# A change to a kernel

A Trainium2 kernel in Tile. Each change is traced through the code before it is run; then its result is given, and at the end why.

## The inputs

From the reference program:

~~~python
kernel_name = 'mk_macaron_d2_jaxref_r4_8c5c6d'
~~~

The reference program's inputs, by name, type and shape:

~~~text
L0_attn_x: float32 [8, 512, 256]
L0_attn_wq: float32 [256, 256]
L0_attn_wk: float32 [256, 256]
L0_attn_wv: float32 [256, 256]
L0_attn_in_proj_w: float32 [768, 256]
L0_attn_in_proj_b: float32 [768]
L0_attn_out_w: float32 [256, 256]
L0_attn_out_b: float32 [256]
L0_ffn_Wg: float32 [256, 8]
L0_ffn_W1: float32 [8, 256, 1024]
L0_ffn_b1: float32 [8, 1024]
L0_ffn_W2: float32 [8, 1024, 256]
L0_ffn_b2: float32 [8, 256]
L1_attn_w_q: float32 [16, 256, 64]
L1_attn_w_k: float32 [16, 256, 64]
L1_attn_w_v: float32 [16, 256, 64]
L1_attn_w_o: float32 [1024, 256]
L1_ffn_gate_w: float32 [16, 256]
L1_ffn_w1: float32 [16, 256, 128]
L1_ffn_w2: float32 [16, 128, 256]
L1_ffn_w3: float32 [16, 256, 128]
L1_ffn_ws1: float32 [256, 256]
L1_ffn_ws2: float32 [256, 256]
L1_ffn_ws3: float32 [256, 256]
~~~

## The kernel

This version passes the check below. Parts that the changes do not touch are left out, as marked.

~~~python
from contextlib import ExitStack
import numpy as np
import concourse.bass as bass
import concourse.tile as tile
from concourse import mybir
from concourse.masks import make_identity
F32 = mybir.dt.float32
BF16 = mybir.dt.bfloat16
I32 = mybir.dt.int32
AF = mybir.ActivationFunctionType
ALU = mybir.AluOpType
AX = mybir.AxisListType
# ... lines 13 to 16 left out
B, S, D = 8, 512, 256
NT = B * S
TT = NT // P
DC = D // P
QT = S // P
# ... lines 22 to 28 left out
NEG = -1.0e30
# ... lines 30 to 33 left out
CH = 512
def bc(ap, axis, n):
    shape = list(ap.shape)
    shape.insert(axis, n)
    return ap.unsqueeze(axis).to_broadcast(shape)
def slot_tiles(t):
    return (t * P * TOPK + E1 * (P - 1)) // P
class Kernel:
    def __init__(self, ctx, tc, w):
# ... lines 43 to 48 left out
        self.x = resid.tile([P, TT, D], F32, name="x")
        x_in = w["x"].rearrange("(t p) d -> p t d", p=P)
        for g in range(TT // QT):
# ... lines 52 to 70 left out
        self.bands = const.tile([P, 2, TT // 2], F32, name="bands")
        nc.vector.tensor_copy(self.bands, iota_i[:, 0:TT].rearrange("p (j c) -> p c j", c=2))
# ... lines 73 to 110 left out
    def clear(self, zero, part, parts):
        for t in PARTS:
            rows = self.slots_d[t].rearrange("(j p) d -> p j d", p=P)
            a, b = slot_tiles(t) * part // parts, slot_tiles(t) * (part + 1) // parts
            self.nc.sync.dma_start(out=rows[:, a:b, :], in_=bc(zero, 1, b - a))
    def ln_tiles(self, pool):
        return pool.tile([P, TT, 2], F32, name="mv"), pool.tile([P, TT], F32, name="rstd")
    def ln_stats(self, pool):
        stats = self.ln_tiles(pool)
        for t in range(0, TT, 8):
            self.ln_range(pool, stats, t, 8)
        return stats
    def ln_range(self, pool, stats, t0, n):
        for t in range(t0, t0 + n):
            self.ln_mean(pool, stats, t)
        self.ln_rest(pool, stats, t0, n, self.ln_root(pool, stats, t0, n))
# ... lines 127 to 130 left out
    def ln_root(self, pool, stats, t0, n):
        y = pool.tile([P, n], F32, name=f"y{n}", bufs=2)
        self.nc.vector.tensor_scalar(y, stats[0][:, t0 : t0 + n, 1], EPS, None, ALU.add)
        self.nc.scalar.activation(y, y, AF.Sqrt)
        return y
    def ln_guess(self, pool, stats, t0, n):
# ... lines 137 to 140 left out
        nc.vector.tensor_scalar(v, stats[0][:, t0 : t0 + n, 1], EPS, None, ALU.add)
# ... lines 142 to 145 left out
        for i in range(3):
# ... lines 147 to 149 left out
            new = stats[1][:, t0 : t0 + n] if i == 2 else small("y", bufs=2)
            nc.vector.scalar_tensor_tensor(new, u, 1.5, y, ALU.add, ALU.mult)
            y = new
    def ln_rest(self, pool, stats, t0, n, y):
        nc = self.nc
        mv, rstd = stats
        ts = slice(t0, t0 + n)
        nc.vector.reciprocal(y, y)
# ... lines 158 to 162 left out
    def ln_apply(self, stats, g, xn, xnT, psum, tag, bufs):
        nc = self.nc
        mv, rstd = stats
        for i in range(QT):
            t = g * QT + i
            nc.vector.tensor_scalar(
                xn[:, i, :], self.x[:, t, :], mv[:, t, 0:1], rstd[:, t : t + 1],
                ALU.subtract, ALU.mult,
            )
        for c in range(DC):
            tp = psum.tile([P, CH], F32, name="tp", tag=tag, bufs=bufs)
            for i in range(QT):
                nc.tensor.transpose(tp[:, i * P : i * P + P], xn[:, i, c * P : c * P + P], self.ident)
            self.evict(xnT[:, c, :], tp, c)
    def evict(self, out, in_, n):
        if n % 2:
            self.nc.scalar.copy(out, in_)
        else:
            self.nc.vector.tensor_copy(out, in_)
    def ffn0(self, n, front):
        with ExitStack() as ctx:
            E = mybir.EngineType
            with self.tc.manual_schedule(engines={E.PE, E.DVE, E.Activation, E.Pool}):
                self._ffn0(ctx, n, front)
    def _ffn0(self, ctx, n, front):
        nc, tc, w = self.nc, self.tc, self.w
        pool = ctx.enter_context(tc.tile_pool(name=f"f0_{n}", bufs=1))
        work = ctx.enter_context(tc.tile_pool(name=f"f0w_{n}", bufs=2))
        psum = ctx.enter_context(tc.tile_pool(name=f"f0p_{n}", bufs=2, space=PSUM))
        WD = D + E0
        xn_d, acc_d = front.xn_d, front.acc_d
        acc_rows = acc_d.rearrange("(t p) d -> p t d", p=P)
        J = TT // 2
        b1 = pool.tile([P, E0, FC], F32, name="b1")
        nc.sync.dma_start(out=b1, in_=w["b1"].rearrange("p (e c) -> p e c", e=E0))
        def weights(e):
            w1 = work.tile([P, DC, FF], F32, name="w1")
            nc.sync.dma_start(out=w1, in_=w["W1"][e].rearrange("(c p) f -> p c f", p=P))
            w2 = work.tile([P, FC, D], F32, name="w2")
# ... lines 202 to 217 stand in the diff
                if g % 2 == 0:
                    front.moments(g + 1, min(2, TT // QT - 1 - g))
                front.columns(g, 0, bank)
                front.columns(g, 1, bank)
                if g + 1 < TT // QT:
                    front.rows(g + 1)
                front.thin(g, bank)
# ... lines 225 to 236 stand in the diff
        b2 = pool.tile([P, E0, D], F32, name="b2")
        nc.sync.dma_start(
            out=b2.rearrange("p e d -> p (e d)"),
            in_=w["b2"].rearrange("e d -> (e d)").unsqueeze(0).to_broadcast([P, E0 * D]),
        )
        M = 15
        sp = psum.tile([P, 2, P], F32, name="sp", tag="tp")
        for c in range(2):
            nc.tensor.transpose(sp[:, c, :], s[:, c].rearrange("p e j -> p (e j)"), self.ident)
        bits = sp.rearrange("p c k -> p (c k)").bitcast(I32)
        high_i = pool.tile([P, D], I32, name="high_i")
        nc.vector.tensor_scalar(high_i, bits, M, None, ALU.arith_shift_right)
        high = pool.tile([P, D], F32, name="high")
        nc.vector.tensor_copy(high, high_i)
        low_i = pool.tile([P, D], I32, name="low_i")
        low = pool.tile([P, D], F32, name="low")
        junk = pool.tile([P, D], F32, name="junk")
        other = pool.tile([P, D], F32, name="other")
        def total(out, weights, r):
            nc.tensor.matmul(out, lhsT=weights, rhs=r, start=True, stop=True)
        def search(vals, between):
            at, found = self.marks[:, 0, :], None
            for b in range(ROUNDS):
                size = float((DIGITS + 1) ** (ROUNDS - 1 - b))
                r = work.tile([P, COUNTED], BF16, name="r", bufs=2)
                ra = work.tile([P, DIGITS - COUNTED], BF16, name="ra", bufs=2)
                for j in range(COUNTED, DIGITS):
                    nc.scalar.activation(
                        other, vals, AF.Sign, bias=at[:, j : j + 1], scale=-1.0,
                        accum_out=ra[:, j - COUNTED : j - COUNTED + 1],
# ... lines 267 to 275 left out
                if b == 0:
                    between()
# ... lines 278 to 335 left out
        shape = [P, 2, E0, J]
        pos_i = pool.tile(shape, I32, name="pos_i")
        nc.vector.tensor_scalar(pos_i, pp, -1.0, None, ALU.add)
        part_i = pool.tile(shape, I32, name="part_i")
        nc.vector.tensor_scalar(part_i, pos_i, 7, None, ALU.arith_shift_right)
        hi = pool.tile(shape, F32, name="hi")
        nc.vector.tensor_copy(hi, part_i)
        part_j = pool.tile(shape, I32, name="part_j")
        nc.vector.tensor_scalar(part_j, pos_i, P - 1, None, ALU.bitwise_and)
        lo = pool.tile(shape, BF16, name="lo")
# ... lines 346 to 350 left out
        for i in range(2):
            t = pool.tile([P, 2, J, SW], BF16, name=f"two{i}")
            nc.gpsimd.memset(t, 0.0)
            twos.append(t)
        def indices(e):
# ... lines 356 to 365 left out
            for k in range(4):
# ... lines 367 to 371 left out
                los.append(lot)
# ... lines 373 to 408 left out
                tp = psum.tile([P, CH], F32, name="tp", tag="tp")
# ... lines 410 to 472 left out
    def attn0(self, front):
        E = mybir.EngineType
        with ExitStack() as ctx, self.tc.manual_schedule(engines={E.PE, E.DVE, E.Activation, E.Pool}):
            self._attn0(ctx, front)
    def _attn0(self, ctx, front):
        nc, tc, w = self.nc, self.tc, self.w
        pool = ctx.enter_context(tc.tile_pool(name="a0", bufs=1))
        work = ctx.enter_context(tc.tile_pool(name="a0w", bufs=2))
        psum = ctx.enter_context(tc.tile_pool(name="a0p", bufs=1, space=PSUM))
        NC = H0 // 4
        N = B * NC
        PAIRS = N // 2
        STEPS = 5
# ... lines 486 to 509 left out
        maskT = work.tile([P, CH], F32, name="raw")[:, :P]
# ... lines 511 to 520 left out
        for i in range(4):
            t = pool.tile([P, QT, 4, 32], F32, name=f"top{i}")
            nc.gpsimd.memset(t, 0.0)
            tops.append(t)
        wide = []
        for i in range(6):
# ... lines 527 to 530 left out
            wide.append((q, k))
        values = []
        for i in range(2):
            t = pool.tile([P, QT, H0, 32], F32, name=f"value{i}")
            nc.gpsimd.memset(t, 1.0)
            values.append(t)
        stats = self.ln_tiles(pool)
        seq, chunk = {}, {}
        def bank(shape, name):
            return psum.tile(shape, F32, name=name, tag="m", bufs=2)
        def normal(b):
            mv, rstd = stats
            st = seq[b] = {}
            xn = st["xn"] = work.tile([P, QT, D], F32, name="xn", bufs=1)
            st["xnT"] = work.tile([P, DC, CH], F32, name="xnT", bufs=1)
            for i in range(QT):
                t = b * QT + i
                nc.vector.tensor_scalar(
                    xn[:, i, :], self.x[:, t, :], mv[:, t, 0:1], rstd[:, t : t + 1],
                    ALU.subtract, ALU.mult,
                )
            rows = self.x[:, b * QT : b * QT + QT, :]
            nc.gpsimd.tensor_tensor(rows, rows, bc(bo, 1, QT), ALU.add)
        def turned(b, c):
            st = seq[b]
            tp = bank([P, CH], "tp")
            for i in range(QT):
                nc.tensor.transpose(tp[:, i * P : i * P + P], st["xn"][:, i, c * P : c * P + P], self.ident)
            nc.scalar.copy(st["xnT"][:, c, :], tp)
        def rope(b, n, c):
            st = seq[b]
            pp = bank([P, CH], "pp")
            for k in range(DC):
                nc.tensor.matmul(
                    pp, lhsT=first[n][:, k, c * P : c * P + P], rhs=st["xnT"][:, k, :],
                    start=(k == 0), stop=(k == DC - 1),
                )
            raw = work.tile([P, CH], F32, name="raw")
            nc.scalar.copy(raw, pp)
            xc = work.tile([P, CH], F32, name=f"xc{c}", bufs=1)
            nc.gpsimd.tensor_tensor(xc, raw, cos, ALU.mult)
            xs = work.tile([P, CH], F32, name=f"xs{c}", bufs=1)
            nc.gpsimd.tensor_tensor(xs, raw, sin, ALU.mult)
# ... lines 574 to 579 left out
        def value(b, half):
# ... lines 581 to 589 left out
            nc.scalar.copy(
                values[b % 2][:, 2 * half : 2 * half + 2, :, :HD0], pp.rearrange("p i (h d) -> p i h d", h=H0)
            )
        def sides(b, m, a):
# ... lines 594 to 601 left out
            nc.scalar.activation(
                t, pq, AF.Identity, bias=bqk[:, a, m : m + 1], scale=(1.0 / HD0**0.5, 1.0)[a]
# ... lines 604 to 612 left out
        def side(b, half):
# ... lines 614 to 619 left out
            nc.scalar.copy(oT, tp)
# ... lines 621 to 630 left out
        def top(p, i):
            a, b = 2 * p, 2 * p + 1
            segments = ([(a, 3)], [(a, 2), (a, 0)], [(a, 1), (b, 1)], [(b, 3)], [(b, 2), (b, 0)])[i]
            sps = [psum.tile([P, 2, CH], F32, name="sp", tag="s", bufs=3) for _ in range(2)]
            at, places = 0, []
            for n, qt in segments:
# ... lines 637 to 644 left out
                places.append((n, qt, at, wd))
                at += wd
            for h in range(4):
                for n, qt, at, wd in places:
                    junk = work.tile([P, CH], BF16, name="junk", bufs=1)
                    nc.vector.tensor_tensor_reduce(
                        out=junk[:, :wd], in0=sps[h // 2][:, h % 2, at : at + wd], in1=mask[:, S - wd :],
                        scale=1.0, scalar=NEG, op0=ALU.add, op1=ALU.max,
# ... lines 653 to 662 left out
        def exps(p, i):
            a, b = 2 * p, 2 * p + 1
            segments = ([(a, 0)], [(a, 1), (a, 3)], [(a, 2), (b, 2)], [(b, 0)], [(b, 1), (b, 3)])[i]
            sts = [psum.tile([P, 2, CH], F32, name="st", tag="s", bufs=3) for _ in range(2)]
# ... lines 667 to 687 left out
            for u in range(2):
                nc.scalar.activation(ex[:, 2 * u : 2 * u + 2, :at], sts[u][:, :, :at], AF.Exp)
        def products(n):
            b, c = divmod(n, NC)
            z = bank([P, CH], "z")
            for kt in range(QT):
                for h in range(4):
                    nc.tensor.matmul(
                        z[32 * h : 32 * h + 32, kt * P :], lhsT=values[b % 2][:, kt, 4 * c + h, :],
                        rhs=chunk[n]["ex", kt][:, h, :], start=(kt == 0), stop=(kt == QT - 1),
                    )
            zs = chunk[n]["zs"] = work.tile([P, CH], F32, name="zs", bufs=1)
            nc.scalar.copy(zs, z)
        def divide(n):
            b, c = divmod(n, NC)
            if c == 0:
                seq[b]["o"] = work.tile([P, QT, D], F32, name="o")
            tp = bank([P, CH], "tpz")
            for qt in range(QT):
                nc.tensor.transpose(
                    tp[:, qt * P : qt * P + P], chunk[n]["zs"][:, qt * P : qt * P + P], self.ident
                )
            tz = work.tile([P, QT, 4, 32], F32, name="tz", bufs=1)
            nc.scalar.copy(tz.rearrange("p q h d -> p (q h d)"), tp)
            rec = work.tile([P, QT, 4], F32, name="rec", bufs=3)
            nc.vector.reciprocal(rec, tz[:, :, :, HD0])
            nc.gpsimd.tensor_tensor(
                seq[b]["o"][:, :, 4 * c * HD0 : 4 * (c + 1) * HD0].rearrange("p q (h d) -> p q h d", h=4),
                tz[:, :, :, :HD0], bc(rec, 3, HD0), ALU.mult,
            )
        def strip():
            return bank([P, CH], "strip")
# ... lines 720 to 726 stand in the diff
        nc.vector.tensor_copy(bvw, bc(bv, 2, P))
        bp = bank([P, D], "bp")
        for c in range(DC):
            nc.tensor.matmul(bp, lhsT=bvw[:, c, :], rhs=wo[:, c, :], start=(c == 0), stop=(c == DC - 1))
        nc.vector.tensor_tensor(bo, bo, bp, ALU.add)
        normal(0)
        for c in range(DC):
            turned(0, c)
        for n in (1, 0):
            for c in range(DC):
                rope(0, n, c)
        self.ln_range(pool, stats, 8, 8)
        for c in range(DC):
            rope(0, 2, c)
        normal(1)
        for c in range(DC):
            turned(1, c)
        for a in (1, 0):
            sides(0, 0, a)
        self.ln_range(pool, stats, 16, 8)
        self.ln_range(pool, stats, 24, 8)
        begin = [
            lambda: sides(0, 1, 1), lambda: sides(0, 1, 0), lambda: value(0, 0), lambda: rope(1, 0, 0),
            lambda: rope(1, 0, 1),
        ]
        for i in range(STEPS):
            top(0, i)
            begin[i]()
            if i == 3:
                lower(0)
        for p in range(PAIRS):
            b, odd = divmod(p, 2)
            a, c = 2 * p, 2 * p + 1
            later = b + 1 < B
            slots = [[[], []] for _ in range(STEPS)]
            def put(i, s, what, *args, when=True):
                if when:
                    slots[i][s].append(lambda: what(*args))
            put(0, 1, lower, c)
            put(1, 0, products, a - 1, when=p > 0)
            put(2, 0, divide, a - 1, when=p > 0)
            put(3, 1, products, a)
            put(4, 0, lower, a + 2, when=p + 1 < PAIRS)
            put(4, 1, divide, a)
            if not odd:
                put(0, 0, rope, b + 1, 1, 0, when=later)
                put(0, 1, rope, b + 1, 1, 1, when=later)
                put(1, 1, value, b, 1)
                put(2, 0, rope, b + 1, 2, 0, when=later)
                put(2, 1, sides, b + 1, 0, 0, when=later)
                put(3, 0, sides, b + 1, 0, 1, when=later)
                put(4, 0, rope, b + 1, 2, 1, when=later)
                put(4, 1, side, b - 1, 0, when=b > 0)
            else:
                put(0, 0, out, b - 1, 0, when=b > 0)
                put(0, 1, side, b - 1, 1, when=b > 0)
                put(0, 1, sides, b + 1, 1, 0, when=later)
                put(1, 1, out, b - 1, 1, when=b > 0)
                put(2, 0, sides, b + 1, 1, 1, when=later)
                put(1, 1, normal, b + 2, when=b + 2 < B)
                put(2, 1, turned, b + 2, 0, when=b + 2 < B)
                put(2, 1, turned, b + 2, 1, when=b + 2 < B)
                put(3, 0, value, b + 1, 0, when=later)
                put(4, 0, rope, b + 2, 0, 0, when=b + 2 < B)
                put(4, 1, rope, b + 2, 0, 1, when=b + 2 < B)
            if odd and b > 0:
                put(2, 0, front.means, b - 1, 0)
                put(3, 0, front.means, b - 1, 2)
# ... lines 795 to 819 stand in the diff
        got = []
        for i, name in enumerate(("w_v", "w_q", "w_k", "w_o")):
            v = t[:, i, :].rearrange("p (c o) -> p c o", c=DC if i < 3 else H1 * DK1 // P)
            nc.sync.dma_start(out=v, in_=w[name].rearrange("(c p) o -> p c o", p=P))
            got.append(v)
        return got
    def attn1(self, weights, one, after):
        with ExitStack() as ctx:
            E = mybir.EngineType
            with self.tc.manual_schedule(engines={E.PE, E.DVE, E.Activation, E.Pool}):
                self._attn1(ctx, weights, one, after)
    def _attn1(self, ctx, weights, one, after):
        nc, tc, w = self.nc, self.tc, self.w
        pool = ctx.enter_context(tc.tile_pool(name="a1", bufs=1, reuse_waits="tile"))
        work = ctx.enter_context(tc.tile_pool(name="a1w", bufs=2, reuse_waits="tile"))
        psum = ctx.enter_context(tc.tile_pool(name="a1p", bufs=1, space=PSUM, reuse_waits="tile"))
        HK = H1 * DK1
        NC = HK // P
        N = B * NC
        wv, wq, wk, wo = weights
        xn, xnT, v, z, chunk = {}, {}, {}, {b: [] for b in range(B)}, {}
        def rows(b, i0, n):
            mv, rstd = self.stats1
            if i0 == 0:
                xn[b] = work.tile([P, QT, D], F32, name="xn", bufs=1)
            for i in range(i0, i0 + n):
                t = b * QT + i
                nc.vector.tensor_scalar(
                    xn[b][:, i, :], self.x[:, t, :], mv[:, t, 0:1], rstd[:, t : t + 1], ALU.subtract, ALU.mult
                )
            if i0 + n == QT:
                ts = slice(b * QT, b * QT + QT)
                nc.gpsimd.tensor_tensor(self.x[:, ts, :], self.x[:, ts, :], xn[b], ALU.add)
        def bank(name):
            return psum.tile([P, CH], F32, name=name, tag="m", bufs=3)
        def columns(b, c):
            if c == 0:
                xnT[b] = work.tile([P, DC, CH], F32, name="xnT")
            tp = bank("tpn")
            for i in range(QT):
                nc.tensor.transpose(tp[:, i * P : i * P + P], xn[b][:, i, c * P : c * P + P], self.ident)
            self.evict(xnT[b][:, c, :], tp, c)
        def value(b, h, i):
# ... lines 863 to 865 left out
            for k in range(DC):
                nc.tensor.matmul(
                    pp, lhsT=xnT[b][:, k, i * P : i * P + P], rhs=wv[:, k, h * CH : h * CH + CH],
# ... lines 869 to 871 left out
        def side(n, a):
# ... lines 873 to 875 left out
            for k in range(DC):
                nc.tensor.matmul(
                    pp, lhsT=(wq, wk)[a][:, k, c * P : c * P + P], rhs=xnT[b][:, k, :],
# ... lines 879 to 885 left out
        def scores(n, half):
# ... lines 887 to 891 left out
            for i in range(2):
                qt = 2 * half + i
                sp = psum.tile([P, 2, CH], F32, name="sp", tag="s", bufs=2)
                sps.append(sp)
# ... lines 896 to 900 left out
            for i, sp in enumerate(sps):
# ... lines 902 to 905 left out
                for j in range(2):
                    nc.scalar.activation(
                        ex[:, j, :], sp[:, j, :], AF.Exp,
# ... lines 909 to 914 left out
            tp = psum.tile([P, QT, P], F32, name="tp", tag="m", bufs=3)
# ... lines 916 to 918 left out
        def reciprocals(n):
            ch = chunk[n]
            rec = work.tile([P, QT, 2], F32, name="rec", bufs=2)
            nc.vector.reciprocal(rec, ch["sums"])
            ch["wide"] = work.tile([P, QT, 2, DK1], F32, name="wide", bufs=1)
            nc.scalar.copy(ch["wide"], bc(rec, 3, DK1))
        def spread(n):
# ... lines 926 to 932 left out
            nc.scalar.copy(ch["rs"], rp)
# ... lines 934 to 944 left out
        def scale(n):
            zn = work.tile([P, CH], F32, name="zn", bufs=11)
            nc.vector.tensor_tensor(zn, chunk[n]["zp"], chunk[n]["rs"], ALU.mult)
            z[n // NC].append(zn)
# ... lines 949 to 958 left out
        front = Front(self, after, ctx)
# ... lines 960 to 962 left out
        def pieces(n):
            for _ in range(n):
                if todo:
                    todo.pop(0)()
# ... lines 967 to 969 left out
        def roots(ranges):
            ys = []
            def first():
                for stats, t0, n in ranges:
                    ys.append(self.ln_root(pool, stats, t0, n))
            def second():
                for (stats, t0, n), y in zip(ranges, ys):
                    self.ln_rest(pool, stats, t0, n, y)
            return [first, second]
        def each(f, *args):
            return lambda: f(*args)
        def gathered(t):
            def late():
                one.add(1, t - 2, range(2, TOPK))
            got = []
            if 0 <= t - 2:
                got = [each(one.add, 1, t - 2, range(0, 2)), late]
            if t < one.parts[1]:
                got.append(each(one.gather, 1, t, 2))
            return got
        a = after.parts[0]
        groups = a // QT
        steps = after.routing(0, front.lg, front.pool, row_psum)
# ... lines 993 to 996 left out
        def listed(n):
            b, c = divmod(n, NC)
            got = gathered(n - 1) if 1 <= n <= one.parts[1] + 2 else []
            if c == 0:
                ranges = []
                if b == 0:
                    ranges.append((self.stats1, QT, 2 * QT))
                elif 2 <= b < B - 1:
                    got += [each(means, self.stats1, (b + 1) * QT + i) for i in range(0, QT, 2)]
                    ranges.append((self.stats1, (b + 1) * QT, QT))
                if 2 <= b <= groups:
                    got += [each(means, after.stats, (b - 2) * QT + i) for i in range(0, QT, 2)]
                    ranges.append((after.stats, (b - 2) * QT, QT))
                if ranges:
                    got += roots(ranges)
                if b < B - 1:
                    got += [each(rows, b + 1, i, 2) for i in range(0, QT, 2)]
            if (b, c) == (groups, 4):
                got += [each(means, after.stats, (b - 1) * QT + i) for i in range(0, QT, 2)]
                got += roots([(after.stats, (b - 1) * QT, QT)])
            return got
        def fill(n, half):
            b, c = divmod(n, NC)
            if half == 0:
# ... lines 1021 to 1023 left out
                if c == 3 and 2 <= b <= groups or (b, c) == (groups, 6):
                    got += turned.pop(0)
# ... lines 1026 to 1031 left out
            elif b > 0 and c < QT:
                got.append(each(project, b - 1, c))
            if b < B - 1:
                if c == 3:
                    got += [each(columns, b + 1, k) for k in range(DC)]
# ... lines 1037 to 1039 left out
        rows(0, 0, QT)
        for k in range(DC):
            columns(0, k)
        side(0, 0)
        side(0, 1)
        for g in range(2 * N + 1):
# ... lines 1046 to 1050 left out
            if half == 1 and n > 0:
                scale(n - 1)
# ... lines 1053 to 1065 left out
            if n < N:
                scores(n, half)
                if half == 1 and (c == 2 and 2 <= b <= groups or (b, c) == (groups, 5)):
                    turned.append(front.units(b - 2 if c == 2 else b - 1, row_psum))
                if n >= NC * groups + 7 and not flags["routed"]:
                    todo += [routing] * max(0, 4 - len(todo))
                pieces(2 - half)
                if flags["routed"] and sends:
                    front.send(sends.pop(0))
# ... lines 1075 to 1078 left out
        scale(N - 1)
        while todo:
            pieces(1)
        while sends:
            front.send(sends.pop(0))
        for i in range(QT):
            project(B - 1, i)
    def topk(self, pool, vals, n, k, hots):
        nc = self.nc
        T = vals.shape[1]
        left = pool.tile([P, T, n], F32, name=f"left{n}")
        nc.vector.tensor_copy(left, vals)
        for r in range(k):
            m = pool.tile([P, T], F32, name="m", bufs=2)
            nc.vector.tensor_reduce(m, left, AX.X, ALU.max)
            yield
            rank = pool.tile([P, T, n], F32, name=f"rank{n}")
            nc.vector.tensor_tensor(rank, left, bc(m, 2, n), ALU.is_equal)
            nc.vector.tensor_tensor(rank, rank, bc(self.desc[:, 0:n], 1, T), ALU.mult)
            yield
            m = pool.tile([P, T], F32, name="m", bufs=2)
            nc.vector.tensor_reduce(m, rank, AX.X, ALU.max)
            nc.vector.tensor_tensor(hots[:, r], rank, bc(m, 2, n), ALU.is_equal)
            yield
            if r < k - 1:
                nc.vector.scalar_tensor_tensor(left, hots[:, r], -2.0, left, ALU.mult, ALU.add)
class Gate:
    def __init__(self, k, n, ctx):
        self.k, nc = k, k.nc
        self.pool = pool = ctx.enter_context(k.tc.tile_pool(name=f"g0_{n}", bufs=1, reuse_waits="tile"))
        self.xn_d = k.dram.tile([NT, D + E0], F32, name=f"xn_d{n}")
        self.acc_d = k.dram.tile([NT, D], F32, name=f"acc_d{n}")
        self.xn_rows = self.xn_d.rearrange("(t p) d -> p t d", p=P)
        self.acc_rows = self.acc_d.rearrange("(t p) d -> p t d", p=P)
        self.wg = pool.tile([P, DC, E0], F32, name="wg")
# ... lines 1114 to 1120 stand in the diff
    def roots(self, g, n, table=True):
        k, at = self.k, (self.pool, self.stats, g * QT, n * QT)
        if table:
            k.ln_rest(*at, k.ln_root(*at))
        else:
            k.ln_guess(*at)
    def moments(self, g, n):
        if n > 0:
            for u in range(g, g + n):
                self.means(u, 0)
                self.means(u, 2)
            self.roots(g, n)
    def keep(self, groups):
        for g in groups:
            if g not in self.kept:
                self.kept.add(g)
                ts = slice(g * QT, g * QT + QT)
                self.k.nc.sync.dma_start(out=self.acc_rows[:, ts, :], in_=self.k.x[:, ts, :])
    def rows(self, g, pooled=(1, 3)):
        nc, (mv, rstd) = self.k.nc, self.stats
        xn = self.xn[g] = self.place([P, QT, D], "xn")
        for i in range(QT):
            t = g * QT + i
            (nc.gpsimd if i in pooled else nc.vector).tensor_scalar(
                xn[:, i, :], self.k.x[:, t, :], mv[:, t, 0:1], rstd[:, t : t + 1], ALU.subtract, ALU.mult
            )
        nc.sync.dma_start(out=self.xn_rows[:, g * QT : g * QT + QT, 0:D], in_=xn)
    def columns(self, g, c, bank):
        nc = self.k.nc
        if c == 0:
            self.xnT[g] = self.place([P, DC, CH], "xnT")
        tp = bank()
        for i in range(QT):
            nc.tensor.transpose(tp[:, i * P : i * P + P], self.xn[g][:, i, c * P : c * P + P], self.k.ident)
        nc.scalar.copy(self.xnT[g][:, c, :], tp)
    def thin(self, g, bank):
        nc = self.k.nc
        lp = bank()[:E0, :]
        for c in range(DC):
            nc.tensor.matmul(
                lp, lhsT=self.wg[:, c, :], rhs=self.xnT[g][:, c, :], start=(c == 0), stop=(c == DC - 1)
            )
        self.line[g] = self.place([P, CH], "line")[:E0, :]
        nc.scalar.copy(self.line[g], lp)
    def tall(self, g, bank):
        nc = self.k.nc
        tp = bank()[:, : QT * E0]
        for i in range(QT):
# ... lines 1169 to 1210 stand in the diff
        self.base = (0, parts[0])
        self.tiles = [slot_tiles(t) for t in parts]
        self.slots_d = [k.slots_d[t] for t in parts]
        self.ys_d = [k.ys_d[t] for t in parts]
        late, most = k.late, max(parts)
        self.slot = [late.tile([P, TOPK, most], I32, name=f"slot{h}", bufs=2) for h in range(2)]
        self.coef = [late.tile([P, TOPK, most], F32, name=f"coef{h}", bufs=2) for h in range(2)]
        self.owner = [late.tile([1, slot_tiles(most)], I32, name=f"owner{h}") for h in range(2)]
        self.stats = k.ln_tiles(late)
        self.sent, self.of_part = [], ([], [])
        self.got, self.y = [], {}
    def rows(self, engine, out, t):
        mv, rstd = self.stats
        engine.tensor_scalar(
            out, self.k.x[:, t, :], mv[:, t, 0:1], rstd[:, t : t + 1], ALU.subtract, ALU.mult
        )
    def send(self, h, t, row):
        nc, tc = self.k.nc, self.k.tc
        key = f"slots{self.n}{h}"
        for r in range(TOPK):
            inst = nc.gpsimd.indirect_dma_start(
                out=self.slots_d[h][:, :],
                out_offset=bass.IndirectOffsetOnAxis(ap=self.slot[h][:, r, t : t + 1], axis=0),
                in_=row, in_offset=None,
                bounds_check=self.tiles[h] * P - 1, oob_is_err=True,
            ).ins
            before = self.sent[-2:-1]
            for other in before:
                tc.add_manual_dep(inst, other.name, SYNC, reason="two transfers at a time")
            tc.declare_no_dep(inst, group=key, keep=before, reason="slots of one part are all different")
            tc.add_to_no_dep_group(key, inst)
            self.sent.append(inst)
            self.of_part[h].append(inst)
    def routing(self, h, lg, pool, row_psum):
# ... lines 1245 to 1251 left out
        nc.scalar.activation(score, score, AF.Exp)
        m = pool.tile([P, HT], F32, name="m", bufs=2)
        nc.vector.tensor_reduce(m, score, AX.X, ALU.add)
        nc.vector.reciprocal(m, m)
# ... lines 1256 to 1322 left out
    def gather(self, h, t, flying):
        nc, tc = self.k.nc, self.k.tc
        y = self.y[h, t] = self.k.late.tile([P, TOPK, D], F32, name="yg", bufs=2)
        for r in range(TOPK):
# ... lines 1327 to 1333 left out
            self.got.append(inst)
    def add(self, h, t, ranks=range(TOPK)):
        at = self.base[h] + t
        x = self.k.x[:, at, :]
        for r in ranks:
            self.k.nc.vector.scalar_tensor_tensor(
                x, self.y[h, t][:, r, :], self.coef[h][:, r, t : t + 1], x, ALU.mult, ALU.add
            )
    def collect(self, h, flying, then=None):
        def step(t):
            def run():
                if t >= 2:
                    self.add(h, t - 2)
                    if then is not None:
                        then(self.base[h] + t - 2)
                if t < self.parts[h]:
                    self.gather(h, t, flying)
            return run
        return [step(t) for t in range(self.parts[h] + 2)]
    def enter(self, ctx):
# ... lines 1354 to 1356 left out
        self.work = ctx.enter_context(tc.tile_pool(name=f"f1w_{n}", bufs=2, reuse_waits="tile"))
        self.route = ctx.enter_context(tc.tile_pool(name=f"f1r_{n}", bufs=1, reuse_waits="tile"))
        self.psum = ctx.enter_context(tc.tile_pool(name=f"f1p_{n}", bufs=1, space=PSUM, reuse_waits="tile"))
        self.xn = k.wide.tile([P, TT, D], F32, name="wide")
        self.xnT, self.acts = {}, {}
# ... lines 1362 to 1385 left out
    def normal(self, g):
        for t in range(g * QT, g * QT + QT):
            self.rows(self.k.nc.vector, self.xn[:, t, :], t)
    def columns(self, g):
        nc = self.k.nc
        self.xnT[g] = self.pool.tile([P, DC, CH], F32, name="xnT", bufs=5)
        for c in range(DC):
            tp = self.psum.tile([P, CH], F32, name="tp", tag="x", bufs=2)
            for i in range(QT):
                nc.tensor.transpose(
                    tp[:, i * P : i * P + P], self.xn[:, g * QT + i, c * P : c * P + P], self.k.ident
                )
            nc.scalar.copy(self.xnT[g][:, c, :], tp)
    def logits(self, g, lg, at):
        for i in range(QT):
            for c in range(DC):
                self.k.nc.tensor.matmul(
                    lg[:, at + i, :], lhsT=self.xnT[g][:, c, i * P : i * P + P], rhs=self.gw[:, c, :],
# ... lines 1404 to 1408 left out
    def shared(self, g):
        nc, x = self.k.nc, self.k.x
        SC = SHARED // P
        def hidden(s):
            hs = []
            def pe():
                for wt in (self.ws1, self.ws3):
                    hp = self.psum.tile([P, CH], F32, name="hp", tag="h", bufs=2)
                    for c in range(DC):
                        nc.tensor.matmul(
                            hp, lhsT=wt[:, c, s * P : s * P + P], rhs=self.xnT[g][:, c, :],
                            start=(c == 0), stop=(c == DC - 1),
                        )
                    hs.append(hp)
                sg = self.work.tile([P, CH], F32, name="sg")
                nc.scalar.activation(sg, hs[0], AF.Silu)
                hs.append(sg)
# ... lines 1426 to 1429 left out
        def outputs(i):
            box = []
            t = g * QT + i
            def pe():
                yp = self.psum.tile([P, D], F32, name="yp", tag="y", bufs=2)
                box.append(yp)
# ... lines 1436 to 1444 left out
    def tile_steps(self):
        k, nc, tc = self.k, self.k.nc, self.k.tc
        psum, work = self.psum, self.work
        where = [(h, i, min(2, self.tiles[h] - i)) for h in range(2) for i in range(0, self.tiles[h], 2)]
        st = [{} for _ in where]
        def load(j):
# ... lines 1451 to 1458 left out
            for other in self.of_part[h]:
                tc.add_manual_dep(inst, other.name, SYNC, reason="all rows of the part are there")
# ... lines 1461 to 1512 left out
        first = sum(h == 0 for h, _, _ in where)
        return load, step, len(where) + 4, first
def advance(steps, n):
    for _ in range(n):
# ... lines 1517 to 1519 left out
class Pump:
    def __init__(self):
        self.units, self.pending = [], None
    def feed(self, more):
        self.units += more
    def run(self, n):
        for _ in range(n):
            if self.units:
                pe, dve = self.units.pop(0)
                pe()
            else:
                dve = None
            if self.pending is not None:
                self.pending()
            self.pending = dve
def ffn1_before(k, f):
    E = mybir.EngineType
    nc = k.nc
    with ExitStack() as ctx, k.tc.manual_schedule(engines={E.PE, E.DVE, E.Activation, E.Pool, E.SP}):
# ... lines 1539 to 1546 left out
        f.columns(0)
        k.ln_range(f.route, f.stats, 8, a - 8)
        f.columns(1)
        f.logits(0, lg, 0)
        f.normal(2)
        f.columns(2)
# ... lines 1553 to 1555 left out
        groups = [f.shared(g) for g in range(TT // QT)]
        pump.feed(groups[0][0] + groups[1][0] + groups[0][1] + groups[2][0])
        steps = f.routing(0, lg, f.route, f.row_psum)
        pump.run(1)
        more = True
        while more:
            more = advance(steps, 3)
            pump.run(1)
        for t in range(a):
            f.send(0, t, f.xn[:, t, :])
# ... lines 1566 to 1570 left out
        pump.feed(groups[1][1] + groups[2][1])
        pump.run(2)
        f.normal(3)
        f.normal(4)
        pump.run(2)
        f.columns(3)
        k.ln_range(f.route, f.stats, a + 8, TT - a - 8)
        pump.run(2)
        f.columns(4)
        f.logits(3, lg, 0)
        for g in range(5, 8):
            f.normal(g)
            pump.run(2)
        pump.run(len(pump.units))
        f.logits(4, lg, QT)
        pump.feed(groups[3][0])
        for g in range(5, 8):
            f.columns(g)
            pump.run(1)
            f.logits(g, lg, (g - 3) * QT)
        pump.feed(groups[4][0] + groups[3][1])
        for g in range(5, 8):
            pump.feed(groups[g][0] + groups[g - 1][1])
        pump.feed(groups[7][1])
        steps = f.routing(1, lg, f.route, f.row_psum)
        more = True
        while more:
            more = advance(steps, 2)
            pump.run(1)
        for t in range(f.parts[1]):
            f.send(1, t, f.xn[:, a + t, :])
        while pump.units or pump.pending:
            pump.run(1)
        def ready(t):
# ... lines 1605 to 1607 left out
        coming = f.collect(0, 2, ready)
        begin, weights = first + 5, None
        for i in range(total):
            step(i)
            if i == begin:
                weights = k.attn1_weights()
            if i >= begin and (i - begin) % 3 == 0 and coming:
                coming.pop(0)()
# ... lines 1616 to 1618 left out
class Front:
    def __init__(self, k, f, ctx):
        self.k, self.f = k, f
        self.pool = ctx.enter_context(k.tc.tile_pool(name="front", bufs=1, reuse_waits="tile"))
# ... lines 1623 to 1625 left out
        self.xn = {}
    def normal(self, t0):
        xn = self.pool.tile([P, QT, D], F32, name="xn")
        for i in range(QT):
            self.f.rows(self.k.nc.gpsimd, xn[:, i, :], t0 + i)
        return xn
    def units(self, g, row_psum):
        k, nc = self.k, self.k.nc
        xn = self.normal(g * QT)
        xnT = self.pool.tile([P, DC, CH], F32, name="xnT")
        def column(c):
            def run():
                tp = row_psum(CH)
                for i in range(QT):
                    nc.tensor.transpose(tp[:, i * P : i * P + P], xn[:, i, c * P : c * P + P], k.ident)
                k.evict(xnT[:, c, :], tp, c)
            return run
        def logits():
            lg = row_psum(QT * E1).rearrange("p (t e) -> p t e", e=E1)
            for i in range(QT):
                for c in range(DC):
                    nc.tensor.matmul(
                        lg[:, i, :], lhsT=xnT[:, c, i * P : i * P + P], rhs=self.gw[:, c, :],
                        start=(c == 0), stop=(c == DC - 1),
                    )
            nc.vector.tensor_copy(self.lg[:, g * QT : g * QT + QT, :], lg)
        return [column(c) for c in range(DC)] + [logits]
    def send(self, t):
        if t % QT == 0:
            self.out = self.pool.tile([P, QT, D], F32, name="xn")
        row = self.out[:, t % QT, :]
        self.f.rows(self.k.nc.gpsimd, row, t)
        self.f.send(0, t, row)
def ffn1_after(k, f, out):
# ... lines 1660 to 1662 left out
    with ExitStack() as ctx, k.tc.manual_schedule(engines={E.PE, E.DVE, E.Activation, E.Pool, E.SP}):
# ... lines 1664 to 1671 left out
        k.ln_range(f.route, f.stats, a, TT - a)
        for g in range(a // QT, TT // QT):
            f.normal(g)
            f.columns(g)
# ... lines 1676 to 1678 left out
        left = {t: 2 for t in range(TT)}
# ... lines 1680 to 1684 left out
        begin = first + 5
        rest = list(range(a // QT))
        for i in range(total):
            step(i)
            if not sending:
                sending = not advance(steps, 4)
                if sending:
                    for t in range(f.parts[1]):
                        f.send(1, t, f.xn[:, a + t, :])
            elif rest and i % 2 == 0:
                f.normal(rest.pop(0))
            if i >= begin and (i - begin) % 3 != 2 and early:
                early.pop(0)()
        last = f.collect(1, 4, done)
        pump = Pump()
        order = list(range(a // QT, TT // QT)) + list(range(a // QT))
        def hidden(g):
            def turned():
                if g not in f.xnT:
                    f.columns(g)
            hs, os_ = f.shared(g)
            (pe, dve), rest = hs[0], hs[1:]
            return [((lambda: (turned(), pe())), dve)] + rest, [
                (pe, (lambda dve=dve, t=g * QT + i: (dve(), done(t)))) for i, (pe, dve) in enumerate(os_)
            ]
        groups = [hidden(g) for g in order]
        pump.feed(groups[0][0])
        for one, two in zip(groups, groups[1:]):
            pump.feed(two[0] + one[1])
        pump.feed(groups[-1][1])
        at = 0
        while pump.units or pump.pending:
            pump.run(1)
            at += 1
            if at % 2 == 0 and early:
                early.pop(0)()
            elif at % 2 == 0 and last:
                last.pop(0)()
        for late in last:
            late()
def tile_kernel(tc, w, out):
    with ExitStack() as ctx:
# ... lines 1727 to 1729 left out
        with ExitStack() as inner:
            front = Gate(k, 1, inner)
            k.attn0(front)
            k.ffn0(1, front)
        k.late = ctx.enter_context(tc.tile_pool(name="late", bufs=1))
        k.wide = ctx.enter_context(tc.tile_pool(name="wide", bufs=1))
        small, large = PARTS
        k.stats1 = k.late.tile([P, TT, 2], F32, name="mv1"), k.late.tile([P, TT], F32, name="rstd1")
        one = Grouped(k, 0, (small, large))
        weights = ffn1_before(k, one)
        two = Grouped(k, 1, (large, small))
        k.attn1(weights, one, two)
# ... lines 1742 to 1784 left out
def program(arrays, body):
    import concourse.bacc as bacc
    nc = bacc.Bacc("TRN2", target_bir_lowering=False, num_devices=1)
    w = {
        name: nc.dram_tensor(f"in_{name}", a.shape, mybir.dt.from_np(a.dtype), kind="ExternalInput").ap()
# ... lines 1790 to 1795 left out
def kernel(**inputs):
# ... lines 1797 to 1800 left out
    return r.results[0]["out_0"].reshape(B, S, D)
~~~

## The check

Each version is built for the chip and then run in the instruction-level simulator with its race detector on. The run must end, and the outputs must be finite and agree with the reference within bounds. A version can fail by a data race, a semaphore race, a deadlock, NaN or inf, wrong values, a read of memory that it has not written, or a refusal by the build. The simulator fills memory that was never written with NaN and refuses most reads of bytes that still belong to an earlier tile. Tile gives a tile its slot at its first write; tiles of one tag take their slots in the order in which the code first writes them, while other ready work may be reordered; a deadlock over slots is found when the kernel is built.

## Change 1, to the kernel above

~~~diff
--- before.py
+++ after.py
@@ -202,16 +202,10 @@
             nc.sync.dma_start(out=w2, in_=w["W2"][e].rearrange("(c p) h -> p c h", p=P))
             return w1, w2
         s = pool.tile([P, 2, E0, J], F32, name="s")
-        def sigmoid(t0, t1):
-            r = front.raw[:, t0:t1, :]
-            nc.scalar.activation(r, r, AF.Exp, scale=-1.0)
-            nc.vector.tensor_scalar(r, r, 1.0, None, ALU.add)
-            nc.vector.reciprocal(r, r)
-            nc.vector.tensor_copy(s[:, :, :, t0 // 2 : t1 // 2], r.rearrange("p (j c) e -> p c e j", c=2))
         def bank():
             return psum.tile([P, CH], F32, name="tp", tag="tp")
-        front.place = lambda shape, name: work.tile(shape, F32, name=name, bufs=3 if name == "xn" else 2)
         if n == 0:
+            front.place = lambda shape, name: work.tile(shape, F32, name=name, bufs=3 if name == "xn" else 2)
             front.moments(0, 1)
             front.rows(0)
             for g in range(TT // QT):
@@ -225,12 +219,10 @@
                 if g > 0:
                     front.tall(g - 1, bank)
                 if g == 6:
-                    sigmoid(0, 24)
+                    front.sigmoid(0, 24)
             front.tall(7, bank)
-            sigmoid(24, TT)
-        else:
-            front.finish(bank, lambda: sigmoid(0, 24))
-            sigmoid(24, TT)
+            front.sigmoid(24, TT)
+        nc.vector.tensor_copy(s, front.raw.rearrange("p (j c) e -> p c e j", c=2))
         wts = weights(0)
         nc.sync.dma_start(out=front.xn_rows[:, :, D:], in_=front.raw)
         front.keep(range(TT // QT))
@@ -720,7 +712,11 @@
         def place(shape, name):
             return work.tile(shape, F32, name={"line": "raw"}.get(name, name), bufs=2 if name == "line" else 1)
         front.place = place
-        units = front.units(range(5))
+        units = front.units()
+        def unit(n=1):
+            for _ in range(n):
+                if len(units) > 4:
+                    units.pop(0)(strip)
         self.ln_range(pool, stats, 0, 8)
         nc.vector.tensor_scalar(bqk[:, 0, :], bqk[:, 0, :], 1.0 / HD0**0.5, None, ALU.mult)
         bvw = work.tile([P, CH], F32, name="xs0", bufs=1)[:, : DC * P].rearrange("p (c o) -> p c o", c=DC)
@@ -795,25 +791,36 @@
                 put(2, 1, front.keep, [b - 1])
             if p == PAIRS - 4:
                 put(3, 1, front.roots, 0, 5, False)
+            if p == PAIRS - 2:
+                put(1, 1, front.roots, 5, 1, False)
+            if p == PAIRS - 1:
+                put(4, 0, front.roots, 6, 1, False)
             if p >= PAIRS - 3:
                 for i in range(0 if p > PAIRS - 3 else 2, STEPS):
                     for u in range(2):
-                        slots[i][u].append(lambda: units.pop(0)(strip) if units else None)
+                        put(i, u, unit)
             for i in range(STEPS):
                 if p + 1 < PAIRS:
                     top(p + 1, i)
-                for unit in slots[i][0]:
-                    unit()
+                for run in slots[i][0]:
+                    run()
                 exps(p, i)
-                for unit in slots[i][1]:
-                    unit()
+                for run in slots[i][1]:
+                    run()
         products(N - 1)
+        unit()
         divide(N - 1)
+        unit(2)
         for half in range(2):
             side(B - 1, half)
         for half in range(2):
             out(B - 1, half)
             front.means(B - 1, 2 * half)
+        unit(len(units))
+        front.roots(B - 1, 1, False)
+        front.rows(B - 1, pooled=(3,))
+        for one in units:
+            one(strip)
     def attn1_weights(self):
         nc, w = self.nc, self.w
         t = self.wide.tile([P, 4, DC * H1 * DK1], F32, name="wide")
@@ -1114,7 +1121,7 @@
         nc.sync.dma_start(out=self.wg, in_=k.w["Wg"].rearrange("(c p) e -> p c e", p=P))
         self.raw = pool.tile([P, TT, E0], F32, name="raw")
         self.stats = k.ln_tiles(pool)
-        self.xn, self.xnT, self.line, self.kept, self.ready = {}, {}, {}, set(), set()
+        self.xn, self.xnT, self.line, self.kept = {}, {}, {}, set()
     def means(self, g, i):
         for t in range(g * QT + i, g * QT + i + 2):
             self.k.ln_mean(self.pool, self.stats, t)
@@ -1169,42 +1176,31 @@
             nc.tensor.transpose(
                 tp[:, i * E0 : i * E0 + E0], self.line[g][:, i * P : i * P + P], self.k.ident[:E0, :E0]
             )
-        nc.vector.tensor_scalar(
-            self.raw[:, g * QT : g * QT + QT, :].rearrange("p t e -> p (t e)"), tp, -87.0, None, ALU.max
-        )
-    def units(self, groups):
+        nc.scalar.copy(self.raw[:, g * QT : g * QT + QT, :].rearrange("p t e -> p (t e)"), tp)
+    def sigmoid(self, t0, t1):
+        nc, r = self.k.nc, self.raw[:, t0:t1, :]
+        nc.vector.tensor_scalar(r, r, -87.0, None, ALU.max)
+        nc.scalar.activation(r, r, AF.Exp, scale=-1.0)
+        nc.vector.tensor_scalar(r, r, 1.0, None, ALU.add)
+        nc.vector.reciprocal(r, r)
+    def units(self):
         def one(g):
             def first(bank):
                 self.columns(g, 0, bank)
             def second(bank):
                 self.columns(g, 1, bank)
-                if g + 1 in groups:
+                if g + 1 < TT // QT - 1:
                     self.rows(g + 1)
             def third(bank):
                 self.thin(g, bank)
             def fourth(bank):
                 self.tall(g, bank)
-                self.ready.add(g)
+                if g >= TT // QT - 2:
+                    self.sigmoid(0 if g < TT // QT - 1 else g * QT, g * QT + QT)
             return [first, second, third, fourth]
         def begin(bank):
-            self.rows(groups[0])
-        return [begin] + [u for g in groups for u in one(g)]
-    def finish(self, bank, between):
-        rest = [g for g in range(TT // QT) if g not in self.ready]
-        self.roots(rest[0], len(rest) - 1, False)
-        self.rows(rest[0])
-        self.rows(rest[1])
-        self.roots(rest[-1], 1, False)
-        self.rows(rest[-1], pooled=(3,))
-        for g in rest:
-            self.columns(g, 0, bank)
-            self.columns(g, 1, bank)
-            self.thin(g, bank)
-            if g - 1 in rest:
-                self.tall(g - 1, bank)
-                if g - 1 == 5:
-                    between()
-        self.tall(rest[-1], bank)
+            self.rows(0)
+        return [begin] + [u for g in range(TT // QT) for u in one(g)]
 class Grouped:
     def __init__(self, k, n, parts):
         self.k, self.n, self.parts = k, n, parts
~~~

### Trace

1. The diff, hunk by hunk.
- `_ffn0`: `sigmoid` leaves. `front.place` is set only for `n == 0`. The `else` with `front.finish` goes. `s` (shape [P, 2, E0, J]) is filled by one copy from `front.raw`.
- `_attn0` head: `front.units()` covers all eight groups. `unit(n)` pops only while more than 4 units are left.
- The pair loop: `front.roots` 5 goes into slot (1,1) of p = PAIRS-2 and `front.roots` 6 into slot (4,0) of p = PAIRS-1. Units enter through `put`.
- The tail: `unit()`, `unit(2)`, `unit(len(units))`, roots and rows of group 7, and then the last units.
- `Gate`: `ready` goes. `tall` evicts through ScalarE. `sigmoid` works in place on `raw`. `second` calls `rows` up to group 6. `finish` goes.

2. Loop sizes. `b, odd = divmod(p, 2)` goes with `divmod(n, NC)` over chunks 2p and 2p+1, so NC is 4, N is 32 and PAIRS is 16. `STEPS = 5` is printed. The unit list has one `begin` plus 8 x 4, which is 33. For group g, `first` is index 4g+1, `second` 4g+2, `third` 4g+3 and `fourth` 4g+4.

3. How many units are popped, and where? At p = 13, i runs over 2..4 with two slots each: indices 0..5. At p = 14 there are ten: 6..15. At p = 15 there are ten: 16..25. Then `unit()` takes 26 and `unit(2)` takes 27 and 28. That makes 29, and 33 - 29 = 4, so `unit(len(units))` pops nothing and the final `for one in units` runs 29..32. The counts agree. `fourth` of group 6 is index 28 and runs `sigmoid(0, 28)`; group 7 runs `sigmoid(28, 32)`. Together they cover all 32 tiles of `raw` once.

4. Does `put(i, u, unit)` bind correctly? `slots[i][s].append(lambda: what(*args))` captures `what` per call of `put`, and `when` is True by default. The loop variable is renamed to `run`, so the function `unit` is not shadowed. This closes.

5. Are statistics ready before each `rows`? `rows(g)` reads `mv[:, t, 0:1]` and `rstd[:, t : t + 1]` for t = 4g..4g+3. Writers of `mv` are `front.means`; the writer of `rstd` is `front.roots`, through `ln_guess`, whose last step writes `new = stats[1][:, t0 : t0 + n]`.
Groups 0 to 4: `front.roots, 0, 5` sits at p = 12, slot (3,1), after `means` of group 4 at p = 11 (b = 5, odd). `begin` calls `rows(0)` at p = 13, slot (2,0). `rows(1)` is index 2, p = 13. `rows(4)` is in `second` of group 3, index 14, p = 14. All come later than the roots.

6. Group 5: `means(5, ...)` is put at p = 13 (b = 6), slots (2,0) and (3,0). `roots` 5 is at p = 14, slot (1,1). `rows(5)` is in `second` of group 4, index 18, the third unit of p = 15 (position 2), slot (1,0). That is ordered properly.

7. Group 6: `means(6, 0)` is at p = 15 (b = 7), slot (2,0), and `means(6, 2)` at slot (3,0). `rows(6)` is in `second` of group 5, index 22. At p = 15 the first index is 16, so the position is 6, which with two per i gives i = 3, u = 0. It is slot (3,0). `put(4, 0, front.roots, 6, 1, False)` puts the roots in slot (4,0), one step later.
Inside slot (3,0) the list is `means(6, 2)` first, since its `put` comes earlier, and then the unit. So `mv` columns 24..27 are written, but is `rstd[:, 24:28]`?

8. Other writers of `rstd` 24..27 in `front.stats`. `roots(0, 5)` covers columns 0..19 (`g * QT, n * QT`), `roots(5, 1)` 20..23, and `roots(6, 1)` 24..27 only at (4,0). `roots(7)` comes after. `front.stats` is `k.ln_tiles(pool)` of the Gate, apart from `stats` of `_attn0`, so the four `self.ln_range(pool, stats, ...)` calls do not fill it. `front.moments` would, but it runs only for `n == 0`. The omitted lines of `_attn0` do not hold any `put`, since the loop body is printed whole.
Nothing has written these columns when `rows(6)` is traced. The program is under `manual_schedule` for DVE, Activation and Pool, so the trace order is the order in each queue. A dependency tracker can only make the later `roots` write wait for the earlier read, never the reverse. The read in `rows(6)` therefore always takes unwritten bytes, on VectorE for i = 0, 2 and on GpSimd for i = 1, 3.

9. What follows from it? `rstd` is the second scalar operand, multiplied into every element of xn. The bytes are the simulator's NaN fill, or old bytes of an earlier owner. If the read were let through, a NaN would go on to `xn_rows`, to the transposes and to `raw`, and the max with -87 comes afterwards.

10. Remaining places. `rows(7)` at the tail follows `front.means(B - 1, ...)` and `front.roots(B - 1, 1, False)`; this is ordered. `xn` tiles from `place` have bufs 1: `rows(6)` takes the slot after both `columns` of group 5, since `second` does its own `columns(g, 1)` first. `rows(7)` follows index 26, `second` of group 6. No cycle arises there. `raw` in `tall` is written by ScalarE from PSUM to SBUF, which is legal, and read by `sigmoid` later. The max on `raw` is SBUF to SBUF. `work` tags are used inside `attn0` only, so group 7 does not outlive them. `front.raw.rearrange("p (j c) e -> p c e j", c=2)` has the shape of `s`, and `raw` lives in the Gate pool, which stays open through `ffn0`.

11. Weighing. One fault, certain on every schedule: `rows(6)` in slot (3,0) of the last pair reads `rstd` columns 24..27 one step before `roots(6)` in slot (4,0) writes them. The first thing met should be the read of unwritten memory; NaN further on is the same fault seen later. The forecast is a failure as a read of never-written memory, with NaN as the alternative label.

Verdict before the run: it reads memory that it has not written, or goes out of bounds (chance of passing: 5 in 100).

### Result

The version read memory that it had not written, or went out of bounds.

~~~text
RuntimeError: Attempt to read data for sbuf tensor rstd_3220 (id: 364) accessed memory that's potentially conflicting with
  - rstd_133 (line 117, 
~~~

## Trying a fix

Steps 7 and 8 already found this fault. `rstd_3220` is then the `rstd` of the second `Gate`, and its unwritten columns still belong to `rstd_133`, likely that of the first `Gate`; the message is cut after line 117. `roots` of group 6 must come after `means(6, 2)` and before the unit.

~~~diff
--- before.py
+++ after.py
@@ -795,5 +795,5 @@
                 put(1, 1, front.roots, 5, 1, False)
             if p == PAIRS - 1:
-                put(4, 0, front.roots, 6, 1, False)
+                put(3, 0, front.roots, 6, 1, False)
             if p >= PAIRS - 3:
                 for i in range(0 if p > PAIRS - 3 else 2, STEPS):
~~~

Slot (3, 0) of the last pair now runs `means(6, 2)`, `roots` of group 6 and then unit 22 with `rows(6)`, because puts keep their order. Groups 5 and 7 already have their roots first, and no count of units or tiles changes. The remaining risk is a second fault hidden behind the early stop: `ln_guess` is partly left out, the new tail has not yet run, and the values of `sigmoid` have not yet been compared. Chance of passing: 88 in 100.

The patched version passed the check.

The run confirms that the moved `put` closes the fault and that no second one stands behind it in the check; the patched version was not run on a chip. The patch cures the order itself. The rest of the change stays, and `roots` of group 6 is only traced one step earlier (`i` = 3 instead of 4), ahead of `exps(p, 3)`. Groups 5 and 7 already have their roots before their rows, so no other printed place needs mending. That `rstd_133` belongs to the first `Gate` stays likely.

## Why change 1 failed

The deciding rule is that a read must follow its writer in traced order: Tile makes a read wait for writes traced before it, and a write traced later comes too late. Before the change, the units covered `range(5)`, whose statistics `front.roots, 0, 5` supplied, and `finish` called `self.roots(rest[0], len(rest) - 1, False)` before it called `rows`. A chip would be harmed too (not run): `rows` would scale group 6 by stale bytes and send the result to `xn_rows` and the gate.

The trace in hindsight. The forecast before the run was right, and the patched version passed with the roots moved alone. Step 7 decided it, and its count holds, as do the pops recounted in step 3. The result settles the doubt in step 9 between "NaN fill, or old bytes of an earlier owner": the message names an earlier tile. Step 8's claim on queue order under `manual_schedule` rests on the builder, not on a printed line. The trace named no second fault, and the patched version met none.

To carry over. When work units are spread over pipeline slots by a counter, compute the slot of each consumer for every group and compare it, including order within the slot, with the hand-placed slot of the statistic it reads.
